# Pool engine's opening sequence: subtracting the first unit's low parts between the memsets of the key-ring constant rows

A Trainium2 kernel in raw Bass, reviewed for correctness before it was run.

## The reference

~~~python
import numpy as np
import jax
import jax.numpy as jnp
def _softmax(x, axis=-1):
    return jax.nn.softmax(x, axis=axis)
def _gelu(x):
    return jax.nn.gelu(x, approximate=True)
def _silu(x):
    return jax.nn.silu(x)
def _sigmoid(x):
    return jax.nn.sigmoid(x)
def _layernorm(x, axis=-1, eps=1e-05):
    m = jnp.mean(x, axis=axis, keepdims=True)
    v = jnp.var(x, axis=axis, keepdims=True)
    return (x - m) / jnp.sqrt(v + eps)
def _scatter_add(tgt, idx, src, axis=0):
    return tgt.at[idx].add(src)
def _segment_sum(src, seg, n):
    return jax.ops.segment_sum(src, seg, n)
kernel_name = 'mk_seq_postln_d1_jaxref_r4_2717a1'
def setup_inputs(seed: int=0):
    np.random.seed(seed)
    _w = jnp.asarray
    def _L0_attn_setup():
        import jax, jax.numpy as jnp
        import numpy as np
        HIDDEN = 256
        HEADS = 16
        HEAD_DIM = HIDDEN // HEADS
        ROPE_BASE = 10000.0
        def _rope_cos_sin(seq_len, dim):
            inv_freq = 1.0 / ROPE_BASE ** (jnp.arange(0, dim, 2, dtype=jnp.float32) / dim)
            t = jnp.arange(seq_len, dtype=jnp.float32)
            freqs = jnp.einsum('i,j->ij', t, inv_freq)
            emb = jnp.concatenate([freqs, freqs], axis=-1)
            return (jnp.cos(emb), jnp.sin(emb))
        def _apply_rope(x, cos, sin):
            x1, x2 = (x[..., 0::2], x[..., 1::2])
            c = cos[..., :x1.shape[-1]]
            s = sin[..., :x1.shape[-1]]
            return jnp.concatenate([x1 * c - x2 * s, x1 * s + x2 * c], axis=-1)
        key = jax.random.key(seed)
        ks = jax.random.split(key, 9)
        B, S = (4, 512)
        lim = 1.0 / np.sqrt(HIDDEN)
        def lin(kw, kb):
            W = jax.random.uniform(kw, (HIDDEN, HIDDEN), jnp.float32, -lim, lim)
            b = jax.random.uniform(kb, (HIDDEN,), jnp.float32, -lim, lim)
            return (W, b)
        Wq, bq = lin(ks[0], ks[1])
        Wk, bk = lin(ks[2], ks[3])
        Wv, bv = lin(ks[4], ks[5])
        Wo, bo = lin(ks[6], ks[7])
        x = jax.random.normal(ks[8], (B, S, HIDDEN), jnp.float32)
        return {'x': x, 'Wq': Wq, 'bq': bq, 'Wk': Wk, 'bk': bk, 'Wv': Wv, 'bv': bv, 'Wo': Wo, 'bo': bo}
    _L0_attn_in = _L0_attn_setup()
    def _L0_ffn_setup():
        import jax, jax.numpy as jnp
        import numpy as np
        EPS = 1e-05
        def _quantize(W):
            gamma = jnp.mean(jnp.abs(W))
            return jnp.clip(jnp.round(W / (gamma + EPS)), -1.0, 1.0)
        key = jax.random.key(seed)
        k_x, k_w1, k_b1, k_w2, k_b2 = jax.random.split(key, 5)
        n_embd = 256
        d_ff = 4 * n_embd
        B, S = (4, 1024)
        bound1 = 1.0 / np.sqrt(n_embd)
        bound2 = 1.0 / np.sqrt(d_ff)
        x = jax.random.normal(k_x, (B, S, n_embd), dtype=jnp.float32)
        W1 = jax.random.uniform(k_w1, (d_ff, n_embd), jnp.float32, -bound1, bound1)
        b1 = jax.random.uniform(k_b1, (d_ff,), jnp.float32, -bound1, bound1)
        W2 = jax.random.uniform(k_w2, (n_embd, d_ff), jnp.float32, -bound2, bound2)
        b2 = jax.random.uniform(k_b2, (n_embd,), jnp.float32, -bound2, bound2)
        return {'x': x, 'W1': W1, 'b1': b1, 'W2': W2, 'b2': b2}
    _L0_ffn_in = _L0_ffn_setup()
    _d = {'L0_attn_x': _L0_attn_in['x'], 'L0_attn_Wq': _L0_attn_in['Wq'], 'L0_attn_bq': _L0_attn_in['bq'], 'L0_attn_Wk': _L0_attn_in['Wk'], 'L0_attn_bk': _L0_attn_in['bk'], 'L0_attn_Wv': _L0_attn_in['Wv'], 'L0_attn_bv': _L0_attn_in['bv'], 'L0_attn_Wo': _L0_attn_in['Wo'], 'L0_attn_bo': _L0_attn_in['bo'], 'L0_ffn_W1': _L0_ffn_in['W1'], 'L0_ffn_b1': _L0_ffn_in['b1'], 'L0_ffn_W2': _L0_ffn_in['W2'], 'L0_ffn_b2': _L0_ffn_in['b2']}
    _x0 = _d['L0_attn_x']
    _d['L0_attn_x'] = jax.random.normal(jax.random.fold_in(jax.random.key(seed), 1), (16, 1024, 256), dtype=_x0.dtype)
    del _x0
    return _d
def reference(L0_attn_x, L0_attn_Wq, L0_attn_bq, L0_attn_Wk, L0_attn_bk, L0_attn_Wv, L0_attn_bv, L0_attn_Wo, L0_attn_bo, L0_ffn_W1, L0_ffn_b1, L0_ffn_W2, L0_ffn_b2):
    def _L0_attn_ref(x, Wq, bq, Wk, bk, Wv, bv, Wo, bo):
        import jax, jax.numpy as jnp
        import numpy as np
        HIDDEN = 256
        HEADS = 16
        HEAD_DIM = HIDDEN // HEADS
        ROPE_BASE = 10000.0
        def _rope_cos_sin(seq_len, dim):
            inv_freq = 1.0 / ROPE_BASE ** (jnp.arange(0, dim, 2, dtype=jnp.float32) / dim)
            t = jnp.arange(seq_len, dtype=jnp.float32)
            freqs = jnp.einsum('i,j->ij', t, inv_freq)
            emb = jnp.concatenate([freqs, freqs], axis=-1)
            return (jnp.cos(emb), jnp.sin(emb))
        def _apply_rope(x, cos, sin):
            x1, x2 = (x[..., 0::2], x[..., 1::2])
            c = cos[..., :x1.shape[-1]]
            s = sin[..., :x1.shape[-1]]
            return jnp.concatenate([x1 * c - x2 * s, x1 * s + x2 * c], axis=-1)
        B, S, _ = x.shape
        scale = HEAD_DIM ** (-0.5)
        def proj(W, b):
            y = jnp.einsum('bsd,ed->bse', x, W) + b
            return y.reshape(B, S, HEADS, HEAD_DIM).transpose(0, 2, 1, 3)
        q = proj(Wq, bq)
        k = proj(Wk, bk)
        v = proj(Wv, bv)
        cos, sin = _rope_cos_sin(S, HEAD_DIM)
        cos = cos[None, None]
        sin = sin[None, None]
        q = _apply_rope(q, cos, sin) * scale
        k = _apply_rope(k, cos, sin)
        attn = jnp.einsum('bhsd,bhtd->bhst', q, k)
        attn = jax.nn.softmax(attn, axis=-1)
        out = jnp.einsum('bhst,bhtd->bhsd', attn, v)
        out = out.transpose(0, 2, 1, 3).reshape(B, S, HIDDEN)
        return jnp.einsum('bsd,ed->bse', out, Wo) + bo
    def _L0_ffn_ref(x, W1, b1, W2, b2):
        import jax, jax.numpy as jnp
        import numpy as np
        EPS = 1e-05
        def _quantize(W):
            gamma = jnp.mean(jnp.abs(W))
            return jnp.clip(jnp.round(W / (gamma + EPS)), -1.0, 1.0)
        Wq1 = _quantize(W1)
        Wq2 = _quantize(W2)
        h = jax.nn.relu(jnp.einsum('bsd,fd->bsf', x, Wq1) + b1)
        out = jnp.einsum('bsf,df->bsd', h, Wq2) + b2
        return out
    x = L0_attn_x
    x = _layernorm(x + _L0_attn_ref(x, L0_attn_Wq, L0_attn_bq, L0_attn_Wk, L0_attn_bk, L0_attn_Wv, L0_attn_bv, L0_attn_Wo, L0_attn_bo), axis=-1)
    x = _layernorm(x + _L0_ffn_ref(x, L0_ffn_W1, L0_ffn_b1, L0_ffn_W2, L0_ffn_b2), axis=-1)
    return x
_drawn_inputs = setup_inputs
def setup_inputs(seed=0):
    import zlib
    import numpy as np
    out = dict(_drawn_inputs(seed))
    spreads = {}
    factors = {'L0_attn_Wq': 8.0,
     'L0_attn_bq': 8.0,
     'L0_attn_Wk': 8.0,
     'L0_attn_bk': 8.0,
     'L0_attn_Wv': 4.871,
     'L0_ffn_b1': 21.642,
     'L0_ffn_b2': 64.0,
     'L0_attn_bv': 4.683,
     'L0_attn_bo': 2.807}
    for name, (base, spread) in spreads.items():
        noise = np.random.default_rng([zlib.crc32(name.encode()), seed]).standard_normal(out[name].shape)
        drawn = base * np.exp(spread * noise) if base else spread * noise
        out[name] = jnp.asarray(drawn.astype(out[name].dtype))
    for name, factor in factors.items():
        out[name] = (out[name] * factor).astype(out[name].dtype)
    return out
~~~

## The kernel before

This version failed with a data race:

~~~text
RaceCondition: Serialization hazard (Pool instruction with Q7 core 2 writing SBUF partitions 32-47 then Pool instruction with Q7 core 0 writing SBUF partitions 32-47): the earlier instruction is Pool instruction #16 and engine Pool is only synchronized with Pool instructions through #14 when the current instruction issues; two Q7 cores both reading, or both writing, the same 16 SBUF partitions at the same time can corrupt data and hang the Pool engine (seen on trn2 hardware). Make the Pool engine wait for the earlier instruction's completion before it issues the current one.
Earlier instruction:
I-65430 :  PL TensorTensor out=[dt.float32r@parts_set+768:[[2048, 128], [1024, 2], [1, 256]]] in=[dt.float32@rot_set+256:[[1024, 128], [512, 2], [1, 256]], dt.float32r@parts_set+512:[[2048, 128], [1024, 2], [1, 256]]] op=AluOpType.subtract  update:S[parts_done]++1
Current instruction:
I-65431 :  PL Memset out=[dt.float32@ka2_set+65536:[[2048, 32], [1, 2048]]] mode=Const constant=1065353216  update:S[rows_set]++1
~~~

Parts that the change does not touch are left out, as marked.

~~~python
import numpy as np
import concourse.bass as bass
from concourse import mybir
from contextlib import ExitStack
B, S, D = 16, 1024, 256
H, HD = 16, 16
F = 1024
P = 128
G = 4
HG = H // G
TQ = S // G
TL = TQ // P
TT = S // P
KC = D // P
FT = F // P
QH = 2
NQ = S // QH
STEPS = QH * TT
VW = HD + 1
PARTS = 2
TERMS = 3
ROWS = TERMS * HD
MROWS = 2
UPPER = P // 2
RING = 3
SC_BANKS = 2
MS_BANKS = 3
HALF = HG // 2
Q_PARTS = [0, 0, 1]
K_PARTS = [0, 1, 0]
EPS = 1e-5
Q_SCALE = HD ** -0.5
NS1 = HG * TT * 2
OWN_STEPS = 4
HALF_TILES = NS1 // QH
IN_WAIT = 12
TERNARY_PIECES = 4
JOBS_BEHIND = ("e0", "o0", "v0", "t3a", "f0", "f2", "g0", "g2")
PROJ_JOBS = {1: [{2: "e0", 3: "e1", 4: "o0", 5: "o1", 6: "v0", 7: "v1"}],
             2: [{0: "e0", 1: "e1", 2: "o0", 3: "o1", 4: "v0", 5: "v1"}, {8: "e0", 9: "e1", 10: "o0", 11: "o1", 12: "v0", 13: "v1"}]}
TAIL_JOBS = {0: "t3a", 1: "t3b", 6: "t4", 8: "f0", 9: "f1", 10: "f2", 11: "f3", 12: "g0", 13: "g1", 14: "g2", 15: "g3"}
SPLIT_STEP = 14
SECOND_SPLIT_STEP = 5
RECIP_AT = (10, 3)
FIRST_NORM = {(1, 1): "sum 0", (1, 2): "sum 1", (1, 3): "stats 0", (3, 2): "stats 1", (3, 3): "moments 0"}
SECOND_SUMS = {(15, 1): "sum 0", (15, 2): "sum 1"}
LAST_PERIOD = 11
LAST_JOBS = {0: "t3a", 1: "t3b", 6: "t4", 7: "f0", 8: "f1", 9: "f2", 10: "f3", 13: "g0", 14: "g1", 15: "g2", 16: "g3"}
LAST_FIRST_NORM = {(1, 1): "sum 0", (1, 2): "sum 1", (2, 1): "stats 0", (2, 3): "stats 1", (3, 0): "moments 0"}
LAST_SECOND_NORM = {(16, 1): "sum 0", (16, 2): "sum 1", (17, 1): "stats 0", (17, 3): "stats 1", (18, 0): "moments 0"}
LAST_RECIP_AT = (3, 3)
LAST_LOW_AT = (6, 2)
SECOND_NORM = {(0, 1): "stats 0", (0, 3): "stats 1", (2, 0): "moments 0"}
MAXIMA_AT = {(OWN_STEPS, 0): "combine 1", (OWN_STEPS, 1): "turn 1",
# ... lines 55 to 100 left out
FIRST_TILES = in_first_unit()
FIRST_LOW_AT = {4: (0,), 5: (1, 2)}
FIRST_VALUES_AT = {6: 2, 14: 3}
FIRST_ORDER = [*range(0, HALF_TILES, 2), *range(1, HALF_TILES, 2)]
# ... lines 105 to 120 left out
def build(nc, x, xt, wqk, bqk, wv, bvc, wo, bo, w1, b1, w2, b2, rope, ident, out):
# ... lines 122 to 124 left out
    ALU = mybir.AluOpType
    ACT = mybir.ActivationFunctionType
    AX = mybir.AxisListType
    qk_d = nc.dram_tensor("qk_parts", (B, 2, D, PARTS, S), fp32).ap()
    v_d = nc.dram_tensor("v_ones", (B, G, P, TT * HG * VW), fp32).ap()
    at_d = nc.dram_tensor("attention", (B, G, P, S), fp32).ap()
    rd_d = nc.dram_tensor("reciprocals", (B, G, H, TQ), fp32).ap()
    m_d = nc.dram_tensor("maxima", (B, G, QH, MROWS, HG * S), fp32).ap()
    with ExitStack() as ctx:
        def sb(name, shape, dt=fp32):
            return ctx.enter_context(nc.sbuf_tensor(name, shape, dt))
        def pb(name, shape):
            return ctx.enter_context(nc.psum_tensor(name, shape, fp32))
        def sem(name):
            return ctx.enter_context(nc.semaphore(name))
# ... lines 140 to 235 left out
        names = """weights_loaded weights_high weights_low xt_high xt_low rope_loaded bias_scaled bias_spread bias_ready bias_folded consts_loaded w1_loaded w2_loaded w1_again w2_again abs_summed sums_ready thresholds_set thr_half signs_done ternary_done
            ones_set halves_done rows_set powers_set xt_loaded v_half even_ready even_taken odd_ready odd_taken v_ready v_taken roped products
            rotated parts_done parts_stored v_stored
            first_rows mx_cleared m_stored m_loaded s1_ready s1_taken max_done mx_turned negated high_done mx_taken
            s2_ready exp_done pv_done o_taken ob_zero
# ... lines 241 to 256 left out
        QK_DMAS = 2 * 2 * TERMS
# ... lines 258 to 286 left out
        def rotate_even(wait, engine, b, g, into=steady_rot):
            cos, sin = table_of(g)
            wait_used(wait, s["roped"], upto(b, g, 2, 0))
            if b:
                wait.wait_ge(s["parts_done"], upto(b, g, 1, 0))
            wait.wait_ge(s["even_taken"], upto(b, g, 2, 2))
            engine.tensor_tensor(into[0], ev_sb[:, :, :], cos, ALU.mult).then_inc(s["products"], 1)
# ... lines 294 to 313 left out
        def split(wait, engine, b, g):
            tt = engine.tensor_tensor
            wait.wait_ge(s["roped"], upto(b, g, 2, 2))
            tt(parts[:, :, :, 1, :], rot[:, :, :, :], parts[:, :, :, 0, :], ALU.subtract).then_inc(s["parts_done"], 1)
        def load_side(queue, i, b, g, tokens, loaded):
            ring, order = ((qa, Q_PARTS), (ka, K_PARTS))[i]
# ... lines 320 to 326 left out
        def _(sp):
# ... lines 328 to 338 left out
            def parts_out(b, g):
                sp.wait_ge(s["parts_done"], upto(b, g, 1, 1))
                for i in range(2):
                    sp.dma_start(
# ... lines 343 to 345 left out
            def first_heads_out(g):
                sp.wait_ge(s["parts_done"], g + 1)
                first_parts_out(g, 0, P // G)
            def first_parts_out(g, begin, end):
# ... lines 350 to 1117 left out
        def _(dve):
# ... lines 1119 to 1319 left out
            def first_low(g):
                out_ = first_parts[g]
                dve.wait_ge(s["first_high"], g + 1)
                dve.wait_ge(s["parts_done"], g)
                for e in range(2):
                    last = nc.vector.tensor_tensor(out_[:, :, e, 1, :], first_rot[g][e], out_[:, :, e, 0, :], ALU.subtract)
                last.then_inc(s["parts_done"], 1)
            nc.vector.memset(mx[:, :], 0.0).then_inc(s["mx_cleared"], 1)
            def first_maxima(begin, end):
# ... lines 1329 to 1413 left out
        def _(pool):
# ... lines 1415 to 1429 left out
                add_bias(b, g, "xn_loaded", upto(b, g, 16, 16), xn, bo_sb, xb, "t3_taken", "xb_done")
            def sum_h1(b, g):
                add_bias(b, g, "h1_done", upto(b, g, 1, 1), h1, b2_sb, h1b, "t6_taken", "h1b_done")
            def power(b, g, moments, var, dst, tag):
                pool.wait_ge(s["moments" + tag], upto(b, g, TL, TL))
                nc.gpsimd.tensor_tensor(var[:, :], moments[:, :, 1], eps_sb[:, :], ALU.add).then_inc(s["var" + tag], 1)
                pool.wait_ge(s["var" + tag], upto(b, g, 1, 1))
                nc.gpsimd.tensor_tensor(dst[:, :], var[:, :], half_sb[:, :], ALU.pow).then_inc(s["rstd" + tag], 1)
            def split_maxima(b, g, qh):
                pool.wait_ge(s["mx_turned"], upto(b, g, QH, qh + 1))
                nc.gpsimd.tensor_tensor(neg[:, :], zeros[:, :], mxt[:, :], ALU.subtract).then_inc(s["negated"], 1)
                pool.wait_ge(s["negated"], upto(b, g, QH, qh + 1))
                wait_used(pool, s["m_stored"], upto(b, g, QH * 32, qh * 32))
                nc.gpsimd.tensor_copy(nm[:, 0, :], neg[:, :]).then_inc(s["high_done"], 1)
                pool.wait_ge(s["high_done"], upto(b, g, QH, qh + 1))
                nc.gpsimd.tensor_tensor(nm[:, 1, :], neg[:, :], nm[:, 0, :], ALU.subtract).then_inc(s["mx_taken"], 1)
            def split_hidden(b, g, n):
                for side in ("even", "odd"):
                    pool.wait_ge(s[f"f_{side}_taken"], upto(b, g, FT // 2, n + 1))
                two = slice(2 * n, 2 * n + 2)
                nc.gpsimd.tensor_copy(hid_r[0][:, two, :], hid[n % 2][:, :, :]).then_inc(s["hid_high"], 1)
                pool.wait_ge(s["hid_high"], upto(b, g, FT // 2, n + 1))
                nc.gpsimd.tensor_tensor(hid_r[1][:, two, :], hid[n % 2][:, :, :], hid_r[0][:, two, :], ALU.subtract
                                        ).then_inc(s["hid_low"], 1)
            def sum_late_x():
                pool.wait_ge(s["xn_loaded"], upto(B - 1, G, 16, 0))
                for tl in range(TL):
                    last = nc.gpsimd.tensor_tensor(xt_sb[:, tl, :], xt_sb[:, tl, :], bo_sb[:, :], ALU.add)
                last.then_inc(s["xb_done"], 1)
            def sum_late_h1(g):
                pool.wait_ge(s["h1_done"], upto(B - 1, g, 1, 1))
                if g == 2:
                    pool.wait_ge(s["t6_taken"], upto(B - 1, g, TL, 0))
                for tl in range(TL):
                    last = nc.gpsimd.tensor_tensor(h1b_of[g][:, tl, :], h1_of[g][:, tl, :], b2_sb[:, :], ALU.add)
                last.then_inc(s["h1b_done"], 1)
            def scale_heads(heads, scale, loaded, number, done):
                pool.wait_ge(s[loaded], 16 * number)
                nc.gpsimd.tensor_tensor(heads, heads, scale, ALU.mult).then_inc(s[done], 1)
            def last_power(b, g, var, dst, tag):
                pool.wait_ge(s["var" + tag], upto(b, g, 1, 1))
                nc.gpsimd.tensor_tensor(dst[:, :], var[:, :], half_sb[:, :], ALU.pow).then_inc(s["rstd" + tag], 1)
            def split_last_hidden(g, n):
                for side in ("even", "odd"):
                    pool.wait_ge(s[f"f_{side}_taken"], upto(B - 1, g, FT // 2, n + 1))
                two = slice(2 * n, 2 * n + 2)
                nc.gpsimd.tensor_tensor(hid_r_of[g][1][:, two, :], hid_of[n][:, :, :], hid_r_of[g][0][:, two, :], ALU.subtract
                                        ).then_inc(s["hid_low"], 1)
            def split_first_norm(b, g):
                pool.wait_ge(s["t4_taken"], upto(b, g, 2, 2))
                wait_used(pool, s["f_ready"], upto(b, g, FT // 2, 0))
                nc.gpsimd.tensor_copy(h1_t[0][:, :], h1_f[:, :]).then_inc(s["split_high"], 1)
                pool.wait_ge(s["split_high"], upto(b, g, 1, 1))
                nc.gpsimd.tensor_tensor(h1_t[1][:, :], h1_f[:, :], h1_t[0][:, :], ALU.subtract).then_inc(s["split_low"], 1)
            def normalise(b, g):
                pool.wait_ge(s["o_loaded"], upto(b, g, KC * 16, KC * 16))
                pool.wait_ge(s["rd_loaded"], upto(b, g, KC * 16, KC * 16))
                wait_used(pool, s["t3_ready"], upto(b, g, 1, 0))
                nc.gpsimd.tensor_tensor(att_t[:, :, :], ao[:, :, :], ar[:, :, :], ALU.mult).then_inc(s["att_done"], 1)
            def finish_first_norm(b, g):
                pool.wait_ge(s["rstd_done"], upto(b, g, 1, 1))
                each = [P, TL, D]
                nc.gpsimd.tensor_tensor(h1[:, :, :], y[:, :, :], mv[:, :, 0:1].broadcast_to(each), ALU.subtract
                                        ).then_inc(s["h1_centred"], 1)
                pool.wait_ge(s["h1_centred"], upto(b, g, 1, 1))
                nc.gpsimd.tensor_tensor(h1[:, :, :], h1[:, :, :], rstd[:, :].unsqueeze(2).broadcast_to(each), ALU.mult
                                        ).then_inc(s["h1_done"], 1)
            def finish_second_norm(b, g):
                power(b, g, mv2, ve2, rstd2, "2_done")
                pool.wait_ge(s["rstd2_done"], upto(b, g, 1, 1))
                each = [P, TL, D]
                nc.gpsimd.tensor_tensor(y2[:, :, :], y2[:, :, :], mv2[:, :, 0:1].broadcast_to(each), ALU.subtract
                                        ).then_inc(s["centred"], 1)
                pool.wait_ge(s["centred"], upto(b, g, 1, 1))
                nc.gpsimd.tensor_tensor(y2[:, :, :], y2[:, :, :], rstd2[:, :].unsqueeze(2).broadcast_to(each), ALU.mult
                                        ).then_inc(s["res_done"], 1)
            def ternary(n, piece):
                each = D * F // P // TERNARY_PIECES
                columns = slice(piece * each, (piece + 1) * each)
                at = n * TERNARY_PIECES + piece
                raw = raw_again[at]
                below = h1[:, :, :].rearrange("p t f -> p (t f)")
                above = att_t[:, :, :].rearrange("p c t -> p (c t)")
                if piece == 0:
                    pool.wait_ge(s["thresholds_set"], 1)
                    pool.wait_ge(first_stored[n + 1], 64)
                    pool.wait_ge(s[("w1_again", "w2_again")[n]], 16 * TERNARY_PIECES)
                wait_used(pool, s["ternary_done"], at)
                nc.gpsimd.tensor_scalar(below, raw, thr[:, 1, n:n + 1], None, ALU.is_lt)
                nc.gpsimd.tensor_scalar(above, raw, thr[:, 0, n:n + 1], None, ALU.is_gt).then_inc(s["signs_done"], 1)
                pool.wait_ge(s["signs_done"], at + 1)
                nc.gpsimd.tensor_tensor((w1_sb, w2_sb)[n][:, :, :].rearrange("p c f -> p (c f)")[:, columns], above, below, ALU.subtract
                                        ).then_inc(s["ternary_done"], 1)
            def last_batch():
                b = B - 1
                finish_second_norm(b - 2, G - 1)
                for st_ in range(G * STEPS):
                    if st_ == 0:
                        nc.gpsimd.memset(high_wo, 0.0).then_inc(s["zeros_made"], 1)
                    elif st_ == 56:
                        scale_heads(low_heads, low_scale, "low_loaded", 2, "low_done")
                    elif st_ == 61:
                        sum_late_x()
                    elif st_ == 63:
                        scale_heads(mid_heads, mid_scale, "mid_loaded", 4, "mid_done")
                    if st_ % TT == 4 and st_ < (G * QH - 1) * TT:
                        after = st_ // TT + 1
                        split_maxima(b, after // QH, after % QH)
                    for k, r in last_tails_at(st_):
                        at = last_tail(k)
                        if r == 3:
                            power(*at, mv, ve, rstd, "_done")
                            finish_first_norm(*at)
                        elif r == 4:
                            sum_h1(*at)
                        elif r == 5:
                            sum_x(*last_tail(k + 1))
                        elif r == 7 and k > 0:
                            finish_second_norm(*last_tail(k - 1))
                        elif r == 8:
                            split_hidden(*at, 0)
                            split_hidden(*at, 1)
                        elif r == 9:
                            if k <= G:
                                normalise(*last_tail(k + 1))
                        elif r == 11:
                            split_hidden(*at, 2)
                            split_hidden(*at, 3)
            def unit(b, g, tail, tail_before):
                proj = projected(b, g)
                if tail if g else tail_before:
                    finish_second_norm(b - 1 + (g - 1) // G, (g - 1) % G)
                for at in proj[:1]:
                    rotate_even(pool, nc.gpsimd, *at)
                if tail:
                    power(b - 1, g, mv, ve, rstd, "_done")
                split_maxima(b, g, 1)
                if tail:
                    finish_first_norm(b - 1, g)
                    sum_h1(b - 1, g)
                for at in proj[:1]:
                    rotate_odd(pool, nc.gpsimd, *at)
                if tail:
                    split_first_norm(b - 1, g)
                for at in proj[:1]:
                    add_products(pool, nc.gpsimd, *at)
                if (b, g) == (0, 2):
                    for piece in range(TERNARY_PIECES - 1):
                        ternary(0, piece)
                elif (b, g) == (0, G - 1):
                    for piece in range(2, TERNARY_PIECES):
                        ternary(1, piece)
                for at in proj[1:]:
                    split_x(*at)
                    split(pool, nc.gpsimd, *proj[0])
                    rotate_even(pool, nc.gpsimd, *at)
                    rotate_odd(pool, nc.gpsimd, *at)
                    split_maxima(b + (g + 1) // G, (g + 1) % G, 0)
                    add_products(pool, nc.gpsimd, *at)
                if tail:
                    split_hidden(b - 1, g, 0)
                    split_hidden(b - 1, g, 1)
                if prepared(b, g)[0] >= 0:
                    sum_x(*prepared(b, g))
                if tail:
                    split_hidden(b - 1, g, 2)
                    split_hidden(b - 1, g, 3)
                if len(proj) < 2:
                    split_maxima(b + (g + 1) // G, (g + 1) % G, 0)
                for at in proj[-1:]:
                    split(pool, nc.gpsimd, *at)
                for at in projected_next(b, g):
                    split_x(*at)
                if (b, g) == (0, 2):
                    ternary(0, TERNARY_PIECES - 1)
                    ternary(1, 0)
                    ternary(1, 1)
                if prepared(b, g)[0] >= 0:
                    normalise(*prepared(b, g))
            def batch(b, tail=True, tail_before=True):
                for g in range(G):
                    unit(b, g, tail, tail_before)
            def first_low(g):
                out_ = first_parts[g]
                pool.wait_ge(s["first_high"], g + 1)
                for e in range(2):
                    last = nc.gpsimd.tensor_tensor(out_[:, :, e, 1, :], first_rot[g][e], out_[:, :, e, 0, :], ALU.subtract)
                last.then_inc(s["parts_done"], 1)
            nc.gpsimd.memset(half_sb[:, :], -0.5).then_inc(s["powers_set"], 1)
            nc.gpsimd.memset(eps_sb[:, :], EPS).then_inc(s["powers_set"], 1)
            nc.gpsimd.memset(zeros[:, :], 0.0).then_inc(s["powers_set"], 1)
            pool.wait_ge(s["powers_set"], 3)
            for i in range(2 * RING + 2):
                if i == 0:
                    split_first(0)
                    split_first(1)
                    pool.wait_ge(s["xt_low"], 2)
                if i in FIRST_LOW_AT:
                    for g in FIRST_LOW_AT[i]:
                        first_low(g)
                base = i % 2 * UPPER
                nc.gpsimd.memset(ka[i // 2][base + ROWS - HD:base + UPPER, :, :].bitcast(fp32), 1.0).then_inc(s["rows_set"], 1)
                pool.wait_ge(s["rows_set"], i + 1)
            split_x(1, 0)
            pool.wait_ge(s["xt_low"], G + 1)
            pool.wait_ge(s["consts_loaded"], 96)
            pool.wait_ge(s["rope_loaded"], 16)
            pool.wait_ge(s["powers_set"], 3)
            split_maxima(0, 0, 0)
            pool.wait_ge(s["bias_folded"], 1)
            batch(0, tail=False, tail_before=False)
            batch(1, tail_before=False)
            for b in range(2, B - 2):
                batch(b)
            batch(B - 2)
            last_batch()
            for n in (2, 3):
                split_hidden(B - 1, 1, n)
            last_power(B - 1, 2, ve_of[2], rstd_of[2], "_done")
            sum_late_h1(2)
            last_power(B - 1, 3, ve_of[3], rstd_of[3], "_done")
            last_power(B - 1, 1, ve2, rstd2, "2_done")
            sum_late_h1(3)
            for g in (2, 3):
                for n in range(FT // 2 - 1):
                    split_last_hidden(g, n)
            last_power(B - 1, 2, ve2, rstd2, "2_done")
            last_power(B - 1, 3, ve2, rstd2, "2_done")
def rope_table():
    one = np.float32(1.0)
    inv = one / np.float32(10000.0) ** (np.arange(0, HD, 2, dtype=np.float32) / np.float32(HD))
    angle = np.arange(S, dtype=np.float32)[None, :] * inv[:, None].astype(np.float32)
    table = np.stack([np.cos(angle), np.sin(angle)], axis=1)
    scale = np.array([HD ** -0.5, 1.0], np.float32)
    table = table[:, :, None, :] * scale[None, None, :, None]
    return np.ascontiguousarray(np.tile(table, (H, 1, 1, 1)).astype(np.float32))
def kernel(**inputs):
    import concourse.bacc as bacc
    from concourse.bass_utils import run_bass_kernel_spmd as run
    a = {n: np.asarray(v) for n, v in inputs.items()}
    def pairs(w):
        return np.moveaxis(w.reshape(H, HD // 2, 2, *w.shape[1:]), 2, 0).reshape(2, P, *w.shape[1:])
    wqk = np.stack([pairs(a["L0_attn_Wq"]), pairs(a["L0_attn_Wk"])])
    wqk = wqk.reshape(2, 2, P, KC, P).transpose(4, 3, 0, 1, 2)
    bqk = np.stack([pairs(a["L0_attn_bq"]), pairs(a["L0_attn_bk"])]).transpose(2, 0, 1)
    arrays = {
        "x": a["L0_attn_x"],
        "xt": a["L0_attn_x"].transpose(0, 2, 1),
        "wqk": wqk,
        "bqk": bqk,
        "wv": a["L0_attn_Wv"].T,
        "bvc": a["L0_attn_bv"].reshape(KC, P).T,
        "wo": a["L0_attn_Wo"].T,
        "bo": a["L0_attn_bo"],
        "w1": a["L0_ffn_W1"].T,
        "b1": a["L0_ffn_b1"].reshape(FT, P).T,
        "w2": a["L0_ffn_W2"].T,
        "b2": a["L0_ffn_b2"],
        "rope": rope_table(),
        "ident": np.eye(P, dtype=np.float32),
    }
    arrays = {n: np.ascontiguousarray(v) for n, v in arrays.items()}
    nc = bacc.Bacc("TRN2", target_bir_lowering=False, num_devices=1)
    args = [nc.dram_tensor(n, v.shape, mybir.dt.from_np(v.dtype), kind="ExternalInput").ap() for n, v in arrays.items()]
    args.append(nc.dram_tensor("out", (B, S, D), mybir.dt.float32, kind="ExternalOutput").ap())
    build(nc, *args)
    r = run(nc, [arrays], core_ids=[0])
    return r.results[0]["out"]
~~~

## The change

The Pool engine fills the constant rows of the key ring with ones and, between those memsets, computes the low parts of the first unit's rotated queries and keys for three token groups. The change makes Pool wait for each group's subtraction to complete, through the existing `parts_done` semaphore, before it issues its next instruction. This keeps a memset that starts at partition 32 or 64 from running while other Q7 cores are still writing those partitions for the subtraction.

~~~diff
--- before.py
+++ after.py
@@ -1626,8 +1626,9 @@
                     pool.wait_ge(s["xt_low"], 2)
                 if i in FIRST_LOW_AT:
                     for g in FIRST_LOW_AT[i]:
                         first_low(g)
+                        pool.wait_ge(s["parts_done"], g + 1)
                 base = i % 2 * UPPER
                 nc.gpsimd.memset(ka[i // 2][base + ROWS - HD:base + UPPER, :, :].bitcast(fp32), 1.0).then_inc(s["rows_set"], 1)
                 pool.wait_ge(s["rows_set"], i + 1)
             split_x(1, 0)
~~~

## The check

The check is the build for the chip, then a run in the instruction-level simulator with its race detector on. The run must end, and the outputs must be finite and agree with the reference within bounds. The ways it can end:

A. it passes
B. a data race: two accesses to the same memory (SBUF, PSUM or DRAM) that nothing orders, a PSUM bank conflict among them
C. a semaphore race: a wait that different increments can meet, or an increment or clear that is not ordered with a wait and can change what the wait sees
D. deadlock or hang: instructions wait on each other for ever, whether the build finds the cycle, the simulator stops, or the run times out
E. NaN or inf turns up in an output or on the way
F. wrong values: finite, but they differ from the reference by more than the check allows
G. a read of memory that was never written or still holds another tile's data, or an access out of bounds
H. the build refuses the kernel: no space, an operand or instruction that the hardware rules do not allow, or a check of the builder such as low-precision accumulation
I. the chip stops the program with an error

## The review, before the run

**The reported hazard.** `first_low(0)` issues two 128-partition subtractions, so Q7 core 2 writes partitions 32-47. The next Pool instruction is the memset for `i = 4`, with `base = 0` and rows `ROWS - HD = 32` to 64 of `ka[2]`. By the tool's message, core 0 handles partitions 32-47 there. The Trainium skill's GPSIMD Engine Reference says consecutive Pool instructions are no barrier between the cores and that a semaphore wait is needed when one reads partitions that a different core wrote in the one before.

The new `pool.wait_ge(s["parts_done"], g + 1)` stands between them. The increment is on `last`, the `e = 1` subtraction, which is #16 in the message. The checker counts synchronization "through #N", so waiting on #16 covers #15 as well.

**Trips of the loop.**
- At `i = 0` to 3 there is no `first_low` subtraction. Each memset is followed by a `rows_set >= i + 1` wait, and the earlier run already got past these trips.
- At `i = 4`, `first_low(0)` is followed by a wait for 1, the memset, and a wait for `rows_set >= 5`.
- At `i = 5`, `first_low(1)` waits for 2 and `first_low(2)` waits for 3. The memset at `base = 64` follows, then `rows_set >= 6`.
- At `i = 6` and 7 only memsets remain. `split_x(1, 0)` comes after `rows_set >= 8`.

The reverse direction, memset then subtraction, is covered by the `rows_set` wait that ends each trip. The two subtractions inside one `first_low` both span all 128 partitions, so each core keeps its own 16 partitions.

**Counts on `parts_done`.** Pool increments it once for each of g = 0, 1, 2, and each new wait names exactly the value its own increment reaches. The fourth increment belongs to DVE's `first_low`, which does `dve.wait_ge(s["parts_done"], g)`. With g = 3 it cannot increment before Pool's third. No foreign increment can satisfy Pool's waits for 1, 2 or 3. The call site of DVE's version is left out, but Pool's table covers 0 to 2, and `first_heads_out` waits for `g + 1`, which fits one increment per group.

**Deadlock.** Each new wait depends only on a Pool instruction already issued. `first_low` waited on `first_high >= g + 1` before the change too. No new cross-engine edge enters a cycle; later memsets are delayed only by the subtraction's completion.

**Data and bounds.** No address, shape or dtype changes. The access in the message, `parts_set+768` with steps `[1024, 2], [1, 256]`, fits a row of 2048 elements for `e = 1`, low part. It subtracts the high part at +512 from the rotation. The ring memset reaches `ka[3]`; the earlier version built with the same index.

**Same hazard elsewhere on Pool.** It needs an instruction that starts at a partition other than 0.
- The visible steady-state helpers (`split_maxima`, `split_hidden`, `finish_first_norm`, `finish_second_norm`, `ternary`) use whole tiles, with a wait before each dependent step.
- `high_wo`, `low_heads` and `mid_heads` in `last_batch` are defined in omitted lines. The memset of `high_wo` follows `finish_second_norm` with no wait on `res_done`, so it would be exposed if its slice started above partition 0. Nothing shown says it does.

**Least trusted place.** Everything after Pool instruction #17 has not been exercised in the version shown, because the earlier run stopped there. The first-unit buffers that `ternary` writes (`first_parts[n + 1]`, and the `h1` and `att_t` scratch) are ordered by `first_stored[n + 1]`. Their alias definitions cannot be read here. The `last_batch` slices are the other unread part.

**Numerics.** The change adds ordering only. The low part is still the rotation minus the stored high part, so no new rounding appears.

The reported fault is closed on every trip of the loop, and the counts work. What remains is latent trouble in omitted code, most likely a second ordering gap.

Chances: A 0.68, B 0.16, C 0.03, D 0.03, E 0.01, F 0.05, G 0.02, H 0.01, I 0.01.

Forecast: A

## The result

The version passed the check. It also gave the right result on a Trainium2 chip.

## Why

**The memset at `i = 4`.** The message's memset writes `ka2_set+65536` with a row of 2048 elements, so it starts at partition 32 and covers 32 partitions. That is `ka[2]` with `base = 0`, since `ROWS - HD` is 48 − 16 = 32. The earlier instruction writes `parts_set+768`. Its steps put `e` at 512 and the low part at 256, so it is the `e = 1` subtraction, the second in `first_low(0)`.

The two instructions write different tensors, so no data dependency existed between them. The clash lay in the cores. By the message, core 2 could still be writing partitions 32-47 for the subtraction when core 0 wrote the same partitions for the memset.

The new `pool.wait_ge(s["parts_done"], g + 1)` asks for 1 after that subtraction, whose `last.then_inc(s["parts_done"], 1)` supplies it. The failing version and the passing one differ only in this line, so the pair of runs shows that the wait removes the hazard.

**The memset at `i = 5`.** Here `base = 64`, so the rows start at partition 96. `first_low(1)` and `first_low(2)` come first, with waits for 2 and 3. The second wait protects this memset. The first stands between subtractions that both start at partition 0 and span 128 partitions, so by this reading the core hazard does not need it. Removing it alone was not run.

**The opposite direction.** Memsets come before subtractions too: the one at `i = 3` before `first_low(0)`, the one at `i = 4` before `first_low(1)`. Each trip already ended with `pool.wait_ge(s["rows_set"], i + 1)`. The message agrees: Pool was synchronized through #14, and #15 and #16 are the two subtractions.

**Counts.** Pool's `first_low` increments once per group, on the second subtraction. After groups 0, 1 and 2 the count is 1, 2 and 3, exactly the values waited for. DVE's `first_low` adds to the same semaphore, but it first executes `dve.wait_ge(s["parts_done"], g)`. Its call is not printed; for g = 3, the group that Pool's table leaves, that is a wait for 3, so it cannot meet one of Pool's waits early. Every call of `split` in the printed code runs on Pool after this loop.

**No cycle.** In code order, each increment's instruction stands before the wait that needs it, on the same engine. That subtraction waits for `first_high`, as it did before the change.

**Slips that would break it (not run).**
- A wait for `g` asks for 0 at `i = 4` and passes at once, which restores the reported hazard. At `i = 5` it asks for 2 after `first_low(2)` and leaves that group's subtraction unordered with the memset at partition 96.
- A wait for `g + 2` asks for 2 at `i = 4`, while the second increment comes from `first_low(1)` later in Pool's own order. Pool would wait for ever.
- A wait placed after the memset comes too late: the memset has been issued with nothing ordering it after the subtraction.

**Numbers.** Only ordering was added; the operands of both subtractions are unchanged, and the outputs agreed with the reference.

**Not settled.** The runs do not show what orders each later Pool instruction that may start above partition 0, such as the memset of `high_wo`. The pass says only that the detector found no conflict there. They also do not show what the wait costs in time.

## On a chip

A simulator pass leaves open whether the real Q7 cores overlap in some way the race detector does not model, and one correct chip run, as here, does not rule out a fault that depends on timing. The Trainium skill's GPSIMD Engine Reference supports this in part: it records stale reads on trn2 when consecutive Pool instructions cross cores without a semaphore wait.

## The review in hindsight

The forecast was right. The deciding step was the count on `parts_done`: "each new wait names exactly the value its own increment reaches", joined to the check that DVE's fourth increment cannot come before Pool's third. The review also checked the memset-to-subtraction direction through `rows_set` rather than only the pair in the message.

One real flaw stands in the statement of intent, which speaks of a memset "that starts at partition 32 or 64". The value 64 is `base`; the slice starts at `base + ROWS - HD`, which is 96. The conclusion is unaffected, because the subtraction covers all 128 partitions.

The doubt over the memset of `high_wo` was reasonable: nothing printed closes it, and the run reported no conflict there.

## What to carry to other kernels

When Pool instructions with different start partitions follow each other, check which core serves which partitions, even if the tensors are unrelated: by the failing run's message, core 0 serves partitions 32-47 of a memset that starts at 32. Put a wait on the earlier instruction's own completion increment before the later one, and check both directions around a loop. When a semaphore has several producers, count each one's increments and confirm that no other producer can reach the awaited value first.
